# A change to a kernel

A Trainium2 kernel in Tile. Each change is traced through the code before it is run; then its result is given, and at the end why.

## The inputs

From the reference program:

~~~python
kernel_name = 'mk_cond_resid_d1_seqx_r4_d36b50'
def setup_inputs(seed: int=0):
    np.random.seed(seed)
    _w = jnp.asarray
    def _rec_inputs():
        import jax
        import jax.numpy as jnp
        _rk = jax.random.key(seed)
        x = -0.0005207 + 1.001 * jax.random.normal(jax.random.fold_in(_rk, 1), (8, 512, 256), jnp.float32)
        _lenS = 512 - jax.random.randint(jax.random.fold_in(_rk, 7), (8,), 0, max(1, 512 // 4) + 1, jnp.int32)
        _lenS2 = 512 - jax.random.randint(jax.random.fold_in(_rk, 8), (8,), 0, max(1, 512 // 4) + 1, jnp.int32)
        fside_Bx8_0 = jax.random.uniform(jax.random.fold_in(_rk, 11), (8, 8), jnp.float32, 0.0, 0.556406)
        condB_sharedgateprob = jax.random.uniform(jax.random.fold_in(_rk, 12), (8,), jnp.float32, 0.0, 0.794948)
        return (x, fside_Bx8_0, condB_sharedgateprob)
    x, fside_Bx8_0, condB_sharedgateprob = _rec_inputs()
    def _L0_cond_setup():
        import jax, jax.numpy as jnp
        import numpy as np
        E, B, S, D, F = (8, 2, 256, 256, 1024)
        key = jax.random.key(seed)
        ks = jax.random.split(key, 9)
        sc_d = 1.0 / np.sqrt(D)
        sc_f = 1.0 / np.sqrt(F)
        hidden_states = jax.random.normal(ks[0], (B, S, D), dtype=jnp.float32)
        gating_probs = jax.nn.softmax(jax.random.normal(ks[1], (B, E), dtype=jnp.float32), axis=-1)
        shared_gate_prob = jax.nn.sigmoid(jax.random.normal(ks[2], (B, 1), dtype=jnp.float32))
        Wg = jax.random.normal(ks[3], (E, D, F), dtype=jnp.float32) * sc_d
        Wu = jax.random.normal(ks[4], (E, D, F), dtype=jnp.float32) * sc_d
        Wd = jax.random.normal(ks[5], (E, F, D), dtype=jnp.float32) * sc_f
        Sg = jax.random.normal(ks[6], (D, F), dtype=jnp.float32) * sc_d
        Su = jax.random.normal(ks[7], (D, F), dtype=jnp.float32) * sc_d
        Sd = jax.random.normal(ks[8], (F, D), dtype=jnp.float32) * sc_f
        return {'hidden_states': hidden_states, 'gating_probs': gating_probs, 'shared_gate_prob': shared_gate_prob, 'Wg': Wg, 'Wu': Wu, 'Wd': Wd, 'Sg': Sg, 'Su': Su, 'Sd': Sd}
    _L0_cond_all = _L0_cond_setup()
    _L0_cond_in = {k: v for k, v in _L0_cond_all.items() if k in ('Wg', 'Wu', 'Wd', 'Sg', 'Su', 'Sd')}
    del _L0_cond_all
    return {'x': x, 'fside_Bx8_0': fside_Bx8_0, 'condB_sharedgateprob': condB_sharedgateprob, 'L0_cond_Wg': _L0_cond_in['Wg'], 'L0_cond_Wu': _L0_cond_in['Wu'], 'L0_cond_Wd': _L0_cond_in['Wd'], 'L0_cond_Sg': _L0_cond_in['Sg'], 'L0_cond_Su': _L0_cond_in['Su'], 'L0_cond_Sd': _L0_cond_in['Sd']}
~~~

## The kernel

This version passes the check below.

~~~python
from contextlib import ExitStack
import concourse.bass as bass
import concourse.tile as tile
from concourse import mybir
from concourse.bass import ts
from concourse.masks import make_identity
from concourse._compat import with_exitstack
F32 = mybir.dt.float32
AF = mybir.ActivationFunctionType
ALU = mybir.AluOpType
PSUM = bass.MemoryType.PSUM
@with_exitstack
def kernel_body(
    ctx: ExitStack,
    tc: tile.TileContext,
    x: bass.AP,
    gates: bass.AP,
    shared_gate: bass.AP,
    Wg: bass.AP,
    Wu: bass.AP,
    Wd: bass.AP,
    Sg: bass.AP,
    Su: bass.AP,
    Sd: bass.AP,
    out: bass.AP,
):
    nc = tc.nc
    B, S, D = x.shape
    E, _, F = Wg.shape
    P = 128
    NT = S // P
    NE = E + 1
    NI = 4
    GRP = F // (NI * P)
    NH = B // NI
    CI = (0.0, 1.0, -1.0, 2.0)
    PAIRS = ((1, 0), (0, 2), (3, 0), (1, 2), (3, 1), (3, 2))
    OWN = (0, 1, 2, 3)
    const = ctx.enter_context(tc.tile_pool(name="const", bufs=1))
    wpool = ctx.enter_context(tc.tile_pool(name="w", bufs=5))
    atpool = ctx.enter_context(tc.tile_pool(name="at", bufs=3))
    upool = ctx.enter_context(tc.tile_pool(name="u", bufs=3))
    xpool = ctx.enter_context(tc.tile_pool(name="xp", bufs=4))
    vpool = ctx.enter_context(tc.tile_pool(name="v", bufs=3))
    bpool = ctx.enter_context(tc.tile_pool(name="b", bufs=2))
    ppool = ctx.enter_context(tc.tile_pool(name="p", bufs=6))
    ddpool = ctx.enter_context(tc.tile_pool(name="dd", bufs=8))
    hpool = ctx.enter_context(tc.tile_pool(name="h", bufs=11))
    sumpool = ctx.enter_context(tc.tile_pool(name="sum", bufs=8))
    tpool = ctx.enter_context(tc.tile_pool(name="t", bufs=2))
    apool = ctx.enter_context(tc.tile_pool(name="ap", bufs=1))
    zpool = ctx.enter_context(tc.tile_pool(name="z", bufs=6))
    spool = ctx.enter_context(tc.tile_pool(name="s", bufs=4))
    dpool = ctx.enter_context(tc.tile_pool(name="d", bufs=2))
    iopool = ctx.enter_context(tc.tile_pool(name="io", bufs=2))
    dram = ctx.enter_context(
        tc.tile_pool(name="dram", bufs=1, space=bass.MemoryType.DRAM)
    )
    ps_g = ctx.enter_context(tc.tile_pool(name="ps_g", bufs=3, space=PSUM))
    ps_o = ctx.enter_context(tc.tile_pool(name="ps_o", bufs=1, space=PSUM))
    ident = const.tile([P, P], F32, name="ident")
    make_identity(nc, ident)
    gp = nc.gpsimd
    ve = nc.vector
    def weights(e):
        return (Wg[e], Wu[e], Wd[e]) if e < E else (Sg, Su, Sd)
    coef = const.tile([P, NE, B], F32, name="coef")
    gt = const.tile([P, B, E], F32, name="gt")
    sgt = const.tile([P, B], F32, name="sgt")
    def load_gates():
        nc.scalar.dma_start(
            gt.rearrange("p b e -> p (b e)"),
            gates.rearrange("b e -> (b e)").partition_broadcast(P),
        )
        nc.scalar.dma_start(sgt, shared_gate.partition_broadcast(P))
    def make_coef():
        rest = const.tile([P, B], F32, name="rest")
        gp.tensor_scalar(rest, sgt, -1.0, 1.0, ALU.mult, ALU.add)
        for e in range(E):
            gp.tensor_tensor(coef[:, e, :], gt[:, :, e], rest, ALU.mult)
        gp.tensor_copy(coef[:, E, :], sgt)
    scratch = {}
    outgoing = []
    xhub = {}
    xdram = {}
    turned = [False, False]
    po_next = [0]
    held = [False, False]
    def new_po(name, turns=False):
        k = po_next[0]
        if held[k]:
            k = 1 - k
        if not turns:
            po_next[0] = 1 - k
        return ps_o.tile([P, S], F32, tag=f"po{k}", name=name), k
    def load_rows(pool, tag, b):
        rows = []
        for c in range(2):
            t = pool.tile([P, 2, D], F32, tag=tag, name=f"xin{b}_{c}")
            nc.sync.dma_start(
                t, x[b].rearrange("(p t) d -> p t d", t=NT)[:, 2 * c : 2 * c + 2, :]
            )
            rows.append(t)
        return rows
    def load_turned(to, b):
        at = x[b].rearrange("(c r t) d -> r t c d", r=32, t=NT)
        for k in (1, 0):
            for q in range(4):
                nc.sync.dma_start(
                    to[k][ts(q, 32)].rearrange("r (t c d) -> r t c d", t=NT, d=32),
                    at[:, :, :, ts(4 * k + q, 32)],
                )
    def first_products(u, rows):
        xt = xhub[0, 0] = xpool.tile([P, 2, S], F32, tag="x", name="x0_0")
        banks = []
        for k in range(2):
            pt, n = new_po(f"ptx0_0_{k}")
            turned[n] = True
            banks.append(pt)
        for m in range(2):
            u.bank[0, 0, m] = new_bank(u, m, "c00")
        def half(t, c):
            return t.rearrange("d (l t h) -> d l t h", l=4, h=32)[:, :, 2 * c : 2 * c + 2]
        def bring(c, k):
            at = banks[k].rearrange("d (l t h) -> d t h l", l=4, h=32)
            for t in range(2):
                nc.tensor.transpose(at[:, 2 * c + t], rows[c][:, t, ts(k, P)], ident)
            (nc.scalar.copy if k else ve.tensor_copy)(half(xt[:, k], c), half(banks[k], c))
        def product(c, m):
            nc.tensor.matmul(
                half(u.bank[0, 0, m], c), u.raw[0][:, m, 0], half(xt[:, 0], c),
                start=c == 0, stop=True, skip_group_check=True,
            )
        bring(0, 0)
        bring(0, 1)
        product(0, 0)
        bring(1, 0)
        product(0, 1)
        bring(1, 1)
        product(1, 0)
        product(1, 1)
    def turn_x(h, rows):
        for i in range(1, NI):
            xt = xpool.tile([P, 2, S], F32, tag="x", name=f"x{h}_{i}")
            for n_, k in enumerate((1, 0)):
                pt, n = new_po(f"ptx{h}_{i}_{k}")
                at = pt.rearrange("d (l t h) -> d t h l", l=4, h=32)
                for t in range(NT):
                    nc.tensor.transpose(at[:, t], rows[i][t // 2][:, t % 2, ts(k, P)], ident)
                turned[n] = True
                if k == 1:
                    nc.scalar.copy(xt[:, 1], pt)
                else:
                    ve.scalar_tensor_tensor(
                        xt[:, 0], xt[:, 1], -CI[i], pt, ALU.mult, ALU.add
                    )
                if n_ == 1:
                    xhub[h, i] = xt
                yield
    def prepare(h):
        def tile_of(name):
            return iopool.tile([P, 2, S], F32, tag="io", name=f"{name}{h}")
        for i in range(NI):
            to = xdram[h, i] = dram.tile([P, 2, S], F32, tag=f"xd{h}_{i}", name=f"xd{h}_{i}")
            rows = [
                zpool.tile([P, S], F32, tag="z", name=f"xin{i}_{k}_{h}") for k in range(2)
            ]
            load_turned(rows, NI * h + i)
            yield
            yield
            both = tile_of(f"xt{i}_")
            for k in (1, 0):
                ve.transpose(both[:, k], rows[k])
                if k == 0 and CI[i] != 0.0:
                    ve.scalar_tensor_tensor(
                        both[:, 0], both[:, 1], -CI[i], both[:, 0], ALU.mult, ALU.add
                    )
                yield
            yield
            for k in (1, 0):
                nc.sync.dma_start(to[:, k], both[:, k])
            yield
        for p, (i, j) in enumerate(PAIRS):
            d = CI[i] - CI[j]
            to = dram.tile([P, 3, S], F32, tag=f"xs{h}_{p}", name=f"xs{h}_{p}")
            at = {}
            for n in (i, j):
                at[n] = tile_of(f"f{p}_{n}_")
                nc.sync.dma_start(at[n], xdram[h, n])
            yield
            yield
            v, B_i, B_j = at[i][:, 0], at[i][:, 1], at[j][:, 1]
            gp.tensor_tensor(v, v, at[j][:, 0], ALU.subtract)
            if d != 1.0:
                gp.tensor_scalar(v, v, 1.0 / d, 0.0, ALU.mult, ALU.add)
            yield
            gp.tensor_tensor(B_j, v, B_j, ALU.add)
            yield
            gp.tensor_tensor(B_i, v, B_i, ALU.add)
            yield
            yield
            yield
            for k, made in enumerate((v, B_j, B_i)):
                nc.sync.dma_start(to[:, k], made)
            scratch[h, p] = to
            yield
    def load_x(h, i):
        xhub[h, i] = xpool.tile([P, 2, S], F32, tag="x", name=f"x{h}_{i}")
        nc.sync.dma_start(xhub[h, i], xdram[h, i])
    def x_difference(u, p):
        i, j = PAIRS[p]
        if u.n == 0 and p in (3, 4):
            v = iopool.tile([P, 2, S], F32, tag="io", name=f"v{u.name}_{p}")[:, 0]
        else:
            v = vpool.tile([P, S], F32, tag="v", name=f"v{u.name}_{p}")
        if (u.h, p) not in scratch:
            d = CI[i] - CI[j]
            ve.tensor_sub(v, xhub[u.h, i][:, 0], xhub[u.h, j][:, 0])
            if d != 1.0:
                nc.scalar.mul(v, v, 1.0 / d)
        else:
            nc.sync.dma_start(v, scratch[u.h, p][:, 0])
        u.V[p] = v
    def x_sums(u, p):
        i, j = PAIRS[p]
        v = u.V[p]
        b = bpool.tile([P, 2, S], F32, tag="b", name=f"b{u.name}_{p}")
        if (u.h, p) not in scratch:
            ve.tensor_add(b[:, 0], v, xhub[u.h, j][:, 1])
            gp.tensor_tensor(b[:, 1], v, xhub[u.h, i][:, 1], ALU.add)
            scratch[u.h, p] = dram.tile(
                [P, 3, S], F32, tag=f"xs{u.h}_{p}", name=f"xs{u.h}_{p}"
            )
            u.store.append((scratch[u.h, p], v, b))
        else:
            nc.sync.dma_start(b, scratch[u.h, p][:, 1:3])
        u.VB[p] = b
    def store_forms(u):
        for to, v, b in u.store:
            nc.sync.dma_start(to[:, 0], v)
            nc.sync.dma_start(to[:, 1:3], b)
        u.store = []
    def touch_banks():
        banks = [
            pool.tile([P, S], F32, tag=tag, name=f"touch{tag}{k}")
            for pool, tag, n in ((ps_g, "g0", 3), (ps_g, "g1", 3), (ps_o, "po0", 1), (ps_o, "po1", 1))
            for k in range(n)
        ]
        zero = zpool.tile([P, 2 * S], mybir.dt.bfloat16, tag="z", name="zero")[:, :S]
        ve.memset(zero, 0.0)
        warm = const.tile([P, 1], F32, name="warm")
        nc.scalar.activation(warm, ident[:, 0:1], AF.Silu)
        for bank in banks:
            nc.tensor.matmul(bank, zero[:, 0:P], zero, start=True, stop=True)
    class Unit:
        pass
    units = []
    for h in range(NH):
        for e in range(NE):
            for g in range(GRP):
                u = Unit()
                u.n, u.h, u.e, u.g = len(units), h, e, g
                u.opens = e == 0 and g == 0
                u.closes = e == NE - 1 and g == GRP - 1
                u.name = f"{h}_{e}_{g}"
                u.raw, u.at, u.U, u.W, u.V, u.VB = {}, {}, {}, {}, {}, {}
                u.Ps, u.Ds, u.f, u.bank, u.h_ = {}, {}, {}, {}, {}
                u.sg, u.rows, u.cols, u.X, u.store = {}, {}, {}, {}, []
                u.sums = []
                u.ad, u.Ud, u.Wd = {}, {}, {}
                units.append(u)
    def load_w(u, i, queue=nc.sync):
        if i not in u.raw:
            u.raw[i] = wpool.tile([P, 2, 2, P], F32, tag="w", name=f"w{u.name}_{i}")
        t = u.raw[i]
        for m in range(2):
            queue.dma_start(
                t[:, m],
                weights(u.e)[m][:, ts(NI * u.g + i, P)].rearrange(
                    "(k p) f -> p k f", p=P
                ),
            )
    def make_at(u, i):
        raw = u.raw[i]
        if CI[i] == 0.0:
            u.at[i] = raw[:, :, 1]
            return
        t = atpool.tile([P, 2, P], F32, tag="at", name=f"at{u.name}_{i}")
        at_of(t, CI[i], raw[:, :, 0], raw[:, :, 1])
        u.at[i] = t
    def at_of(t, c, a, A):
        if c == -1.0:
            gp.tensor_tensor(t, A, a, ALU.subtract)
        else:
            gp.tensor_tensor(t, a, A, ALU.add)
            if c == 2.0:
                gp.tensor_tensor(t, t, a, ALU.add)
    def w_difference(u, p):
        i, j = PAIRS[p]
        U = upool.tile([P, 2, P], F32, tag="u", name=f"u{u.name}_{p}")
        gp.tensor_tensor(U, u.at[i], u.at[j], ALU.subtract)
        u.U[p] = U
    def w_sums(u, p):
        i, j = PAIRS[p]
        d = CI[i] - CI[j]
        W = bpool.tile([P, 2, 2, P], F32, tag="wb", name=f"wb{u.name}_{p}")
        a = [u.raw[k][:, :, 0] for k in (i, j)]
        if d != 1.0:
            for r in range(2):
                nc.scalar.mul(W[:, r], a[r], d)
                a[r] = W[:, r]
        gp.tensor_tensor(W[:, 0], u.U[p], a[0], ALU.subtract)
        gp.tensor_tensor(W[:, 1], a[1], u.U[p], ALU.subtract)
        u.W[p] = W
    def load_d(u):
        t = dpool.tile([P, NI, D], F32, tag="wd", name=f"wd{u.name}")
        r0 = NI * u.g * P
        nc.sync.dma_start(
            t, weights(u.e)[2][r0 : r0 + NI * P].rearrange("(c p) d -> p c d", p=P)
        )
        u.raw_d = t
    def make_ad(u):
        a, A = u.raw_d[:, :, 0:P], u.raw_d[:, :, P : 2 * P]
        t = dpool.tile([P, NI - 1, P], F32, tag="ad", name=f"ad{u.name}")
        for i in range(NI):
            u.ad[i] = A[:, i]
            if CI[i] != 0.0:
                u.ad[i] = t[:, i - 1]
                at_of(u.ad[i], CI[i], a[:, i], A[:, i])
        u.a2 = dpool.tile([P, NI, P], F32, tag="a2", name=f"a2{u.name}", bufs=1)
        gp.tensor_scalar(u.a2, a, 2.0, 0.0, ALU.mult, ALU.add)
    def d_forms(u, p):
        i, j = PAIRS[p]
        lo, hi = min(i, j), max(i, j)
        U = upool.tile([P, P], F32, tag="ud", name=f"ud{u.name}_{p}", bufs=6)
        gp.tensor_tensor(U, u.ad[i], u.ad[j], ALU.subtract)
        W = upool.tile([P, 2, P], F32, tag="wd", name=f"wd{u.name}_{p}", bufs=6)
        at, d = U.unsqueeze(1).to_broadcast([P, 2, P]), CI[i] - CI[j]
        for c, a in ((2.0, u.a2), (1.0, u.raw_d)):
            if d >= c:
                gp.tensor_tensor(W, at, a[:, lo : hi + 1 : hi - lo, 0:P], ALU.subtract)
                at, d = W, d - c
        u.Ud[p] = U
        u.Wd[p] = {lo: W[:, 0], hi: W[:, 1]}
    def new_bank(u, m, name, spare=False):
        if spare and u.n == 0:
            turned[m] = False
            return ps_o.tile([P, S], F32, tag=f"po{m}", name=f"{name}{m}_{u.name}")
        return ps_g.tile([P, S], F32, tag=f"g{m}", name=f"{name}{m}_{u.name}")
    def finish(u, m, i, j, bank):
        if m == 0:
            s = spool.tile([P, S], F32, tag="sg", name=f"sg{i}{j}_{u.name}")
            nc.scalar.activation(s, bank, AF.Silu)
            u.sg[i, j] = s
        else:
            b = NI * u.h + j
            t = hpool.tile([P, S], F32, tag="h", name=f"h{i}{j}_{u.name}")
            ve.scalar_tensor_tensor(
                t, u.sg[i, j], coef[:, u.e, b : b + 1], bank, ALU.mult, ALU.mult
            )
            u.h_[i, j] = t
    def P_step(u, i, m):
        if (i, i, m) not in u.bank:
            bank = u.bank[i, i, m] = new_bank(u, m, f"c{i}{i}", i == 3)
            nc.tensor.matmul(
                bank, u.raw[i][:, m, 0], xhub[u.h, i][:, 0], start=True, stop=True
            )
        bank = u.bank[i, i, m]
        if i < 3:
            t = ppool.tile([P, S], F32, tag="p", name=f"P{i}{m}_{u.name}")
            nc.scalar.copy(t, bank)
            u.Ps[i, m] = t
        for p, (k, j) in enumerate(PAIRS):
            if max(k, j) == i:
                o = u.Ps[min(k, j), m]
                t = o
                if i < 3:
                    t = zpool.tile([P, S], F32, tag="z", name=f"f{k}{j}{m}_{u.name}")
                if k == i:
                    ve.tensor_sub(t, o, bank)
                else:
                    ve.tensor_sub(t, bank, o)
                u.f[p, m] = t
    def Q_step(u, i, m):
        bank = u.bank[i, i, m]
        nc.tensor.matmul(
            bank, u.at[i][:, m], xhub[u.h, i][:, 1],
            start=False, stop=True, skip_group_check=True,
        )
        t = ddpool.tile([P, S], F32, tag="dd", name=f"D{i}{m}_{u.name}")
        u.Ds[i, m] = t
        if u.n == 0 and m == 1:
            nc.scalar.copy(t, bank)
        finish(u, m, i, i, bank)
        if u.n or m == 0:
            nc.scalar.copy(t, bank)
    def seed(u, p):
        i, j = PAIRS[p]
        for m in range(2):
            u.bank[j, i, m] = new_bank(u, m, f"c{j}{i}")
            nc.scalar.copy(u.bank[j, i, m], u.f[p, m])
    def R1_step(u, p, m):
        i, j = PAIRS[p]
        bank = u.bank[j, i, m]
        nc.tensor.matmul(
            bank, u.U[p][:, m], u.V[p], start=False, stop=True, skip_group_check=True
        )
        other = new_bank(u, m, f"c{i}{j}")
        u.bank[i, j, m] = other
        ve.tensor_sub(other, u.Ds[j, m], bank)
    def R_step(u, p, m, r):
        i, j = PAIRS[p] if r == 0 else PAIRS[p][::-1]
        bank = u.bank[i, j, m]
        nc.tensor.matmul(
            bank, u.W[p][:, r, m], u.VB[p][:, r],
            start=False, stop=True, skip_group_check=True,
        )
        if r == 1:
            ve.tensor_add(bank, bank, u.Ds[j, m])
        finish(u, m, i, j, bank)
    def h_sums(u, p):
        i, j = PAIRS[p]
        if u.n + 1 == len(units):
            return
        u.X[p] = tpool.tile([P, S], F32, tag="t", name=f"X{p}_{u.name}")
        ve.tensor_sub(u.X[p], u.h_[j, i], u.h_[i, j])
        for k, l in ((i, j), (j, i)):
            for which, n in (("rows", k), ("cols", l)):
                u.sums.append((which, n, (k, l)))
    def add_sum(u):
        which, n, at = u.sums.pop(0)
        sums = getattr(u, which)
        first = n not in sums
        if first:
            sums[n] = sumpool.tile([P, S], F32, tag="sum", name=f"{which}{n}_{u.name}")
        gp.tensor_tensor(sums[n], u.h_[n, n] if first else sums[n], u.h_[at], ALU.add)
    def flush_sums(u, which, n):
        while any(w == which and k == n for w, k, _ in u.sums):
            add_sum(u)
    def closes(u):
        return u.n + (2 if u.h + 1 == NH else 1) == len(units) * (u.h + 1) // NH
    def down(u, acc):
        def tile_of(key):
            acc[key] = apool.tile(
                [P, S], F32, tag=f"acc{key[0]}{key[1]}", name=f"acc{key[0]}{key[1]}_{u.h}"
            )
            return acc[key]
        def put(key, bank, s):
            if key not in acc:
                if s == 1.0:
                    nc.scalar.copy(tile_of(key), bank)
                else:
                    nc.scalar.mul(tile_of(key), bank, s)
            elif s == 1.0:
                ve.tensor_add(acc[key], bank, acc[key])
            elif s == -1.0:
                ve.tensor_sub(acc[key], acc[key], bank)
            else:
                ve.scalar_tensor_tensor(acc[key], bank, s, acc[key], ALU.mult, ALU.add)
        def seeded(key, w, b):
            po, k = new_po(f"{key[0]}{key[1]}_{u.name}")
            full = key in acc and not turned[k]
            turned[k] = False
            if full:
                nc.scalar.copy(po, acc[key])
            nc.tensor.matmul(
                po, w, b, start=not full, stop=True, skip_group_check=full
            )
            return po, full
        def carried(key, w, b):
            po, full = seeded(key, w, b)
            if full:
                nc.scalar.copy(acc[key], po)
            else:
                put(key, po, 1.0)
            return po if full else acc[key]
        def single(key, w, b):
            po, k = new_po(f"{key[0]}{key[1]}_{u.name}")
            turned[k] = False
            nc.tensor.matmul(po, w, b, start=True, stop=True)
            return po, k
        def pair(p):
            i, j = PAIRS[p]
            d = CI[i] - CI[j]
            A, k = single(("r", p), u.Wd[p][i], u.h_[i, j])
            put(("B", j), A, 1.0)
            held[k] = True
            yield
            args = u.Wd[p][j], u.h_[j, i]
            if p in OWN and not closes(u):
                carried(("S", p), *args)
            else:
                if p in OWN:
                    o, full = seeded(("S", p), *args)
                    if not full:
                        ve.tensor_add(o, o, acc["S", p])
                else:
                    o, _ = single(("s", p), *args)
                put(("B", i), o, -1.0)
                put(("V", p), o, -1.0)
            yield
            nc.tensor.matmul(
                A, u.Ud[p], u.X[p], start=False, stop=True, skip_group_check=True
            )
            if closes(u):
                ve.tensor_add(A, A, acc["V", p])
                put(("b", i), A, 1.0 / d)
                put(("b", j), A, -1.0 / d)
            else:
                put(("V", p), A, 1.0)
            held[k] = False
            po_next[0] = 1 - k
            yield
        done = {}
        for what in (0, 1, 2, 3, 4, "p0", "q0", 5, "q1", "p1", "q2", "p2", "q3", "p3"):
            if isinstance(what, int):
                yield from pair(what)
                continue
            i = int(what[1])
            if what[0] == "p":
                flush_sums(u, "rows", i)
                done[what] = carried(("b", i), u.raw_d[:, i, 0:P], u.rows[i])
            else:
                flush_sums(u, "cols", i)
                if closes(u):
                    carried(("B", i), u.ad[i], u.cols[i])
                else:
                    po, _ = single(("q", i), u.ad[i], u.cols[i])
                    put(("B", i), po, 1.0)
                done[what] = True
            if closes(u) and f"p{i}" in done and f"q{i}" in done:
                if CI[i] != 0.0:
                    put(("B", i), done[f"p{i}"], -CI[i])
                for r in (0, 1):
                    ends[u.h, i, r] = acc["bB"[r], i]
            yield
    def residual(acc, h):
        for i in range(NI):
            c, b, B = CI[i], acc["b", i], acc["B", i]
            v, A = xhub[h, i][:, 0], xhub[h, i][:, 1]
            for to, x_, s in ((b, v, 1.0), (b, A, c), (B, A, 1.0 + c * c), (B, v, c)):
                if s == 1.0:
                    ve.tensor_add(to, to, x_)
                elif s == -1.0:
                    ve.tensor_sub(to, to, x_)
                elif s != 0.0:
                    ve.scalar_tensor_tensor(to, x_, s, to, ALU.mult, ALU.add)
                else:
                    continue
                yield
    BACK = [(0, 1), (0, 0), (2, 1), (2, 0), (1, 1), (1, 0), (3, 1), (3, 0)]
    backs = {}
    def turn_back(h, i, r):
        if i not in backs:
            backs[i] = iopool.tile([P, S // 32, 2, 32], F32, tag="io", name=f"to{h}_{i}")
        t = backs[i]
        ve.transpose(t[:, :, r], ends.pop((h, i, r)).rearrange("p (c d) -> p c d", d=32))
        if (i, 1 - r) not in BACK[BACK.index((i, r)):]:
            del backs[i]
            at = out[NI * h + i].rearrange("s (k q d) -> q s k d", k=2, d=32)
            for q in range(4):
                outgoing.append((at[q], t[ts(q, 32)]))
    last_rows = {}
    tails = {}
    ended = {}
    end_rows = {}
    def end_step(kind, i):
        if kind == "turn":
            t = iopool.tile([P, 2, S], F32, tag="io", name=f"end{i}")
            for r in range(2):
                ve.transpose(t[:, r], ends.pop((NH - 1, i, r)))
            ended[i] = t
        elif kind == "store":
            to = end_rows[i] = dram.tile([S, D], F32, tag=f"end{i}", name=f"endrows{i}")
            at = to.rearrange("(c r t) d -> r t c d", r=32, t=NT)
            for r in range(2):
                for q in range(4):
                    outgoing.append((
                        at[:, :, :, ts(4 * r + q, 32)],
                        ended[i][ts(q, 32), r].rearrange("r (t c d) -> r t c d", t=NT, d=32),
                    ))
        else:
            at = end_rows[i].rearrange("(p t) d -> p t d", t=NT)
            last_rows[i] = xpool.tile([P, NT, D], F32, tag="x", name=f"endin{i}")
            nc.sync.dma_start(last_rows[i], at)
    def tail(u, i, j, c):
        first = (j, c) not in tails
        if first:
            pool, tag = (ps_g, f"g{c}") if j == 2 else (ps_o, f"po{c}")
            tails[j, c] = pool.tile([P, 2, D], F32, tag=tag, name=f"tail{j}_{c}")
        for t in range(2):
            nc.tensor.matmul(
                tails[j, c][:, t], u.h_[i, j][:, ts(2 * c + t, P)], u.raw_d[:, i],
                start=first and t == 0, stop=True, skip_group_check=True,
            )
    def store_rows(j, c):
        b = NI * (NH - 1) + j
        xr = last_rows[j][:, 2 * c : 2 * c + 2]
        for t in (0, 1) if j == NI - 1 and c == 1 else (slice(0, 2),):
            ve.tensor_add(xr[:, t], tails[j, c][:, t], xr[:, t])
            at = out[b].rearrange("(p c t) d -> p c t d", c=2, t=2)[:, c]
            nc.sync.dma_start(at[:, t], xr[:, t])
    def hub_steps(u):
        crowded = u.opens or u.n + 1 == len(units)
        steps = "Q00 Q01 P10 P11 P20 P21 Q10 Q11 Q20 Q21 P30 P31 R00 "
        for what in (steps + ("R01 Q30 Q31" if crowded else "Q30 R01 Q31")).split():
            yield what[0], int(what[1]), int(what[2])
    def gate_up(u, nxt):
        def differences(p):
            x_difference(u, p)
            w_difference(u, p)
        def sums(p):
            x_sums(u, p)
            w_sums(u, p)
        for p, make in ((0, w_difference), (0, w_sums), (1, w_difference), (1, w_sums)):
            make(u, p)
        if u.n:
            make_at(u, 3)
        w_difference(u, 2)
        ahead = ((0, x_difference), (0, x_sums), (1, x_difference), (1, x_sums), (2, x_difference))
        if u.n:
            for p, make in ahead:
                make(u, p)
        step = 0
        for kind, i, m in hub_steps(u):
            if (kind, i, m) == ("P", 3, 0) and u.n or (kind, i, m) == ("Q", 1, 0) and u.n == 0:
                seed(u, 0)
            if (kind, i, m) == ("P", 3, 0) and u.n == 0:
                seed(u, 1)
            if kind == "Q":
                Q_step(u, i, m)
            elif kind == "P":
                P_step(u, i, m)
                if u.n == 0 and m == 1 and i in (1, 3):
                    for p, make in ahead[:2] if i == 1 else ahead[2:3]:
                        make(u, p)
            else:
                R1_step(u, 0, m)
            step += 1
            if step == 2 and u.n and nxt is not None:
                make_ad(u)
            if step in (3, 5, 7, 9, 11, 13) and u.n and nxt is not None:
                d_forms(u, (step - 3) // 2)
            yield
        if u.n == 0:
            for p, make in ahead[3:]:
                make(u, p)
            make_ad(u)
            for p in range(len(PAIRS)):
                d_forms(u, p)
        for p in range(len(PAIRS)):
            last = p + 1 == len(PAIRS)
            if p + 3 < len(PAIRS):
                differences(p + 3)
            if nxt is not None:
                if p >= 2:
                    load_w(nxt, p - 2)
                    if p < 5:
                        make_at(nxt, p - 2)
            store_forms(u)
            if p == 5 and nxt is not None:
                load_d(nxt)
            if not last and u.n:
                seed(u, p + 1)
            for m in range(2):
                if not last:
                    R1_step(u, p + 1, m)
                elif nxt is not None:
                    P_step(nxt, 0, m)
                yield
                for r in range(2):
                    R_step(u, p, m, r)
                    if m == 1 and r == 1:
                        h_sums(u, p)
                        if u.n == 0 and p + 2 < len(PAIRS):
                            seed(u, p + 2)
                        if p + 2 < len(PAIRS):
                            sums(p + 2)
                    yield
    HUB = "GGD" * 8
    BLOCK = "GGDGGDGGD"
    ORDER = HUB + BLOCK * 6
    FIRST = "TGGTGGTGG" + "G" * 16 + BLOCK * 5
    LAST = HUB + BLOCK + "GGXGGXGGX" * 5 + "X" * 17
    TAILS = [
        tuple(int(n) for n in what)
        for what in (
            "000 100 001 101 200 201 300 301 110 111 010 011 210 211 310 311 "
            "220 020 120 221 021 121 330 030 130 331 031 131 320 321 230 231"
        ).split()
    ]
    END_STEPS = {
        7: (("turn", 0), ("store", 0)), 16: (("turn", 1), ("store", 1)),
        20: (("turn", 2), ("store", 2)), 24: (("turn", 3), ("store", 3)),
        22: (("load", 0),), 31: (("load", 1),), 38: (("load", 2),), 45: (("load", 3),),
    }
    TAKE = 22
    ends = {}
    since_close = 1000
    AHEAD_AT = (8, 11, 14, 17, 20)
    REST_IN, REST_AT = range(11, 16), (7, 13, 19)
    BACK_AT = (6,10,11,13,15,18,20,23)
    HAND = {mybir.EngineType.PE, mybir.EngineType.Pool}
    by_hand = ExitStack()
    by_hand.enter_context(
        tc.manual_schedule(engines=HAND | {mybir.EngineType.Activation})
    )
    load_w(units[0], 0, nc.scalar)
    load_gates()
    touch_banks()
    loaded = []
    for i in range(NI):
        loaded.append(load_rows(hpool, "h", i))
        if i:
            load_w(units[0], i)
    turning = turn_x(0, loaded)
    first_products(units[0], loaded[0])
    for m in range(2):
        P_step(units[0], 0, m)
    load_d(units[0])
    make_coef()
    for i in range(NI):
        make_at(units[0], i)
    behind, acc, ahead = iter(()), {}, prepare(1)
    for u in units:
        final = u.closes
        if u.opens and u.h:
            since_close = 0
        nxt = units[u.n + 1] if u.n + 1 < len(units) else None
        g = gate_up(u, nxt)
        nG = nD = 0
        for what in FIRST if u.n == 0 else LAST if nxt is None else ORDER:
            if what == "G":
                if nG == TAKE:
                    for _ in behind:
                        pass
                    if u.opens:
                        acc = {}
                        rest = residual(acc, u.h)
                    behind = down(u, acc) if nxt is not None else iter(())
                if final and nxt is not None and nG in (18, 21, 24, 27):
                    load_x(u.h + 1, (nG - 18) // 3)
                if nxt is None:
                    for what_, i in END_STEPS.get(nG, ()):
                        end_step(what_, i)
                if outgoing:
                    nc.sync.dma_start(*outgoing.pop(0))
                if nG > TAKE and nG % 2 == 0 and u.sums:
                    add_sum(u)
                for _ in range(2 if u.n and units[u.n - 1].opens else 1):
                    if nG < TAKE and u.n and units[u.n - 1].sums:
                        add_sum(units[u.n - 1])
                next(g)
                nG += 1
            elif what == "T":
                for _ in range(2):
                    next(turning, None)
            elif what == "X":
                i, j, c = TAILS.pop(0)
                tail(u, i, j, c)
                if all(at[1:] != (j, c) for at in TAILS):
                    store_rows(j, c)
            else:
                next(behind, None)
                since_close += 1
                nD += 1
                if u.n >= 2 and nD in AHEAD_AT:
                    next(ahead, None)
                if nD in REST_AT and u.n % (len(units) // NH) in REST_IN:
                    next(rest, None)
                if u.opens and since_close in BACK_AT:
                    turn_back(u.h - 1, *BACK[BACK_AT.index(since_close)])
        for _ in g:
            pass
        if u.closes:
            for _ in ahead:
                pass
        if u.n == 0:
            by_hand.close()
            by_hand.enter_context(tc.manual_schedule(engines=HAND))
        for _ in turning:
            pass
    by_hand.close()
_INS = [
    "x",
    "fside_Bx8_0",
    "condB_sharedgateprob",
    "L0_cond_Wg",
    "L0_cond_Wu",
    "L0_cond_Wd",
    "L0_cond_Sg",
    "L0_cond_Su",
    "L0_cond_Sd",
]
_OUTS = [((8, 512, 256), "float32")]
def kernel(**inputs):
    import numpy as _np
    import concourse.bacc as _bacc
    import concourse.tile as _tile
    from concourse import mybir as _mybir
    from concourse.bass_utils import run_bass_kernel_spmd as _run
    nc = _bacc.Bacc("TRN2", target_bir_lowering=False, num_devices=1)
    arrays, args = {}, []
    for name in _INS:
        a = _np.ascontiguousarray(inputs[name])
        arrays[f"in_{name}_dram"] = a
        args.append(nc.dram_tensor(f"in_{name}_dram", a.shape, _mybir.dt.from_np(a.dtype), kind="ExternalInput").ap())
    for i, (shape, dtype) in enumerate(_OUTS):
        dt = _mybir.dt.from_np(_np.dtype(dtype))
        args.append(nc.dram_tensor(f"out_{i}_dram", shape, dt, kind="ExternalOutput").ap())
    with _tile.TileContext(nc) as tc:
        kernel_body(tc, *args)
    r = _run(nc, [arrays], core_ids=[0])
    got = tuple(r.results[0][f"out_{i}_dram"] for i in range(len(_OUTS)))
    return got[0]
~~~

## The check

Each version is built for the chip and then run in the instruction-level simulator with its race detector on. The run must end, and the outputs must be finite and agree with the reference within bounds. A version can fail by a data race, a semaphore race, a deadlock, NaN or inf, wrong values, a read of memory that it has not written, or a refusal by the build. The simulator fills memory that was never written with NaN and refuses most reads of bytes that still belong to an earlier tile. Tile gives a tile its slot at its first write; tiles of one tag take their slots in the order in which the code first writes them, while other ready work may be reordered; a deadlock over slots is found when the kernel is built.

## Change 1, to the kernel above

~~~diff
--- before.py
+++ after.py
@@ -366,10 +366,13 @@
                 bank, u.raw[i][:, m, 0], xhub[u.h, i][:, 0], start=True, stop=True
             )
         bank = u.bank[i, i, m]
-        if i < 3:
-            t = ppool.tile([P, S], F32, tag="p", name=f"P{i}{m}_{u.name}")
+        if i < 3 or u.n == 0:
+            pool, tag = (ppool, "p") if i < 3 else (sumpool, "sum")
+            t = pool.tile([P, S], F32, tag=tag, name=f"P{i}{m}_{u.name}")
             nc.scalar.copy(t, bank)
             u.Ps[i, m] = t
+            if i == 3:
+                bank = t
         for p, (k, j) in enumerate(PAIRS):
             if max(k, j) == i:
                 o = u.Ps[min(k, j), m]
@@ -522,12 +525,9 @@
                 done[what] = carried(("b", i), u.raw_d[:, i, 0:P], u.rows[i])
             else:
                 flush_sums(u, "cols", i)
-                if closes(u):
-                    carried(("B", i), u.ad[i], u.cols[i])
-                else:
-                    po, _ = single(("q", i), u.ad[i], u.cols[i])
-                    put(("B", i), po, 1.0)
-                done[what] = True
+                po, _ = single(("q", i), u.ad[i], u.cols[i])
+                put(("B", i), po, 1.0)
+                done[what] = po
             if closes(u) and f"p{i}" in done and f"q{i}" in done:
                 if CI[i] != 0.0:
                     put(("B", i), done[f"p{i}"], -CI[i])
@@ -621,7 +621,7 @@
         if u.n:
             for p, make in ahead:
                 make(u, p)
-        step = 0
+        step, first = 0, [("P", 1, 1), ("Q", 2, 1), ("P", 3, 1)]
         for kind, i, m in hub_steps(u):
             if (kind, i, m) == ("P", 3, 0) and u.n or (kind, i, m) == ("Q", 1, 0) and u.n == 0:
                 seed(u, 0)
@@ -631,11 +631,11 @@
                 Q_step(u, i, m)
             elif kind == "P":
                 P_step(u, i, m)
-                if u.n == 0 and m == 1 and i in (1, 3):
-                    for p, make in ahead[:2] if i == 1 else ahead[2:3]:
-                        make(u, p)
             else:
                 R1_step(u, 0, m)
+            if u.n == 0 and (kind, i, m) in first:
+                p, make = ahead[first.index((kind, i, m))]
+                make(u, p)
             step += 1
             if step == 2 and u.n and nxt is not None:
                 make_ad(u)
@@ -698,12 +698,12 @@
     ends = {}
     since_close = 1000
     AHEAD_AT = (8, 11, 14, 17, 20)
-    REST_IN, REST_AT = range(11, 16), (7, 13, 19)
+    REST_IN, REST_AT = range(11, 16), (13, 18, 23)
     BACK_AT = (6,10,11,13,15,18,20,23)
     HAND = {mybir.EngineType.PE, mybir.EngineType.Pool}
     by_hand = ExitStack()
     by_hand.enter_context(
-        tc.manual_schedule(engines=HAND | {mybir.EngineType.Activation})
+        tc.manual_schedule(engines=HAND | {mybir.EngineType.Activation, mybir.EngineType.DVE})
     )
     load_w(units[0], 0, nc.scalar)
     load_gates()
~~~

### Trace

1. The hunks, in order.
- H1, `P_step`: in unit 0, i == 3 also copies its bank into an SBUF tile of `sumpool` tag "sum" (bufs 8, [128,512] f32), and the three subtractions read that tile in place of the bank (po0/po1).
- H2, `down`: the "q" steps always use `single` plus `put(("B", i), po, 1.0)`; `carried(("B", i), ...)` in closing units is gone. Touches po0/po1 and `acc["B", i]`.
- H3/H4, `gate_up`: in unit 0 `ahead[0]` is made after P11, `ahead[1]` after Q21, `ahead[2]` after P31. Tags "v", "b", dram "xs".
- H5: `REST_AT` moves from (7,13,19) to (13,18,23).
- H6: DVE joins the hand-ordered engines for unit 0.

2. H1, operands. `nc.scalar.copy(t, bank)` is PSUM to SBUF on ScalarE. `ve.tensor_sub(t, o, bank)` with k == 3 covers pairs 2, 4, 5, with `o = u.Ps[0/1/2, m]` and `t = o`; both inputs are now SBUF from partition 0, so the same quadrant. `bank = t` rebinds only the local name; `Q_step` reads `u.bank[i, i, m]`, still the PSUM tile, and accumulates with `start=False`. The copy is taken before that matmul in trace order, so the values equal those read before. `u.Ps[3, m]` is never read, since `min(k, j)` is at most 2.

3. H1, slots of "sum". P30 and P31 of unit 0 take two of 8. Their readers are the three subtractions directly after the copy. The first `add_sum` tile of unit 0 comes at `nG > TAKE`, later in every engine's order. Those subtractions need only `Ps` tiles and the copy, so both slots are free before the 8 rows/cols tiles need them.

4. H2, values. Is `acc["B", i]` present? In a closing unit pair 0 puts ("B",0) and ("B",1), pair 1 ("B",2), pair 2 ("B",3), all before "q0". `put` with 1.0 gives `ve.tensor_add(acc[key], bank, acc[key])`, one PSUM input. `carried` produced acc + product; this produces the same sum. `done["q.."]` is used only through `in done`.

5. H2, lifetime of `done["p i"]`, a po tile when `full`. Alternation in a closing unit: pair(4) takes A on bank k, o on 1-k, ends with `po_next[0] = 1 - k`. p0 takes bank a, q0 takes 1-a; `CI[0]` is 0, no read. Pair 5 follows; then q1 bank c, p1 bank 1-c, and `put(("B",1), done["p1"], -1.0)` comes in the same step as p1. q2/p2 and q3/p3 repeat this. `single` and `seeded` both call `new_po` once, so the alternation is unchanged, and each p bank is read before the next `new_po`. Removed with `carried`: two ScalarE copies per q and their dependences on `acc["B", i]`. The add now writes that tile, and `turn_back` and `end_step` read it through `ends` later in trace order.

6. H5, counting. GRP = 1024/512 = 2, NE = 9, NH = 2: 36 units, 18 per half. ORDER holds 8 + 18 = 26 "D", so nD = 13, 18, 23 all occur. Units 11 to 15 give 15 calls of `next(rest)`. Yields: i=0 (c=0): s = 1,0,1,0, two; i=1: 1,1,2,1, four; i=2: 1,-1,2,-1, four; i=3: 1,2,5,2, four. Total 14, within 15. For h=1 these are units 29 to 33, before the closing unit 34 (34+2 = 36).

7. H5, position. TAKE = 22 falls after HUB (16 G, 8 D) and 6 G of the first block: D9 and D10 come before, D11 after nG reaches 22. So nD 13, 18, 23 lie inside `down` of the same unit. `down` has 18 + 8 = 26 yields. D11 to D13 are pair 0; D14 to D16 pair 1; D17, D18 two steps of pair 2; D23 the first step of pair 4. Could a residual add fall between a seed copy `nc.scalar.copy(po, acc[key])` and the write-back `nc.scalar.copy(acc[key], po)`, and be overwritten? Both lie in one call of `carried`, with no yield between. The residual adds touch only "b" and "B" and commute with the puts. The last used call is the second in unit 15; `load_x(u.h + 1, ...)` comes in unit 17, after every read of `xhub[0, i]`.

8. H3/H4, who writes before reads. FIRST = "TGGTGGTGG": each T advances `turning` twice, so x1 exists after T1, x2 after T2, x3 after T3. Crowded steps: Q00 Q01 | P10 P11 | P20 P21 | Q10 Q11 Q20 Q21 P30 P31 R00 R01 Q30 Q31. `x_difference(0)` after P11 reads x1, x0: present. `x_sums(0)` after Q21 reads `u.V[0]`, x0, x1; `u.VB[0]` is first read by `R_step` after the hub. `x_difference(1)` after P31 reads x0, x2; `u.V[1]` is read by `R1_step(u, 1, m)` later. R00 needs `u.V[0]`, written at P11. Order within "v" stays 0,1,2 and within "b" 0,1. `first` here does not clash with the locals of other functions.

9. H3/H4, Pool order. The `gp.tensor_tensor(b[:, 1], ...)` of `x_sums(0)` stays after `w_difference(u, 2)` and before `make_ad`; no other Pool work is traced between P11 and Q21.

10. H6, deadlock question. With PE, Pool, ACT and DVE all in code order, data waits point backwards; a cycle needs a first write whose slot is freed only by a later instruction. Tags written in unit 0:
- "z" (6): `zero`, then f for pairs 0, 1, 3 times two m, six tiles. The sixth reuses `zero`, freed by the touch matmuls. `prepare` starts only at `u.n >= 2`.
- "p" (6): P0, P1, P2 times two.
- g0 (3): c00, c11, c22. `seed(u, 0)` at Q10 needs c00, last read at P20's `tensor_sub` (i < 3 reads banks: pairs with max 0 are none, so c00 ends at Q00's copy). Correction: c00 is free after Q00. `seed(u, 1)` at P30 takes c11's slot, free after Q10. R00's `other`, a DVE write, takes c22's, free after Q20.
- po0/po1: P30 reuses them after x3's evacuation in T3.
- "h" (11): 8 row tiles, then h00 (9th), h11, h22 (11th); h33 reuses rows freed by the transposes.
- "v" (3): v0, v1, v2; pairs 3, 4 use "io"; v5 at p=2 needs v0, whose store is issued at p=0.
- "b" (2): `sums(2)` follows pair 0's `R_step` and its store.
- "h" later: h tiles of pairs are freed by Pool `add_sum` and `down`, which start after nG 22. After pair p the count is 4 + 2(p+1) live at most; pair 3 needs 12 against 11. Is one freed earlier? FIRST: 22 G ends after the hub (16 steps) and pair 0; pair 1 starts at G23, with the "D" steps from after G22+2. h10 and h01 need `down` pair 0 (D1, D2), X0, and four `add_sum` calls at nG 24, 26, 28, 30. The twelfth tile comes in pair 3 (G35 to G40), after those.
- "t" (2): X2 (G34) needs X0, read at D3 (after G30).
The body of `manual_schedule` is not printed.

11. Weighing. No value changes, no read precedes its write, and every slot examined is freed by an earlier instruction. The riskiest new item is DVE in code order in unit 0, where a slot cycle would be refused as a deadlock; the tightest case, the twelfth "h" tile, is closed by `add_sum(u)` at nG 24 to 30 and `down` pair 0. Next is `put(("B", i), done[f"p{i}"], -CI[i])`, closed by its place directly after the p bank is filled. The forecast is a pass.

Verdict before the run: it passes the check (chance of passing: 85 in 100).

### Result

The version deadlocked.

~~~text
DeadlockException: Deadlock detected!
Tile w0_0_1_1_574 (needed by I-575, InstDMACopy from kernel.py::277) is waiting for a slot of tag 'w' of pool 'w' (bufs=5); all of that tag's slots are held by w0_0_0_0_124, w0_0_0_1_157, w0_0_0_2_164, w0_0_0_3_171, w0_0_1_0_520.
Tile wd0_1_0_1153 (needed by I-1154, InstDMACopy from kernel.py::318) is waiting for a slot of tag 'wd' of pool 'd' (bufs=2); all of that tag's slots are held by wd0_0_0_199, wd0_0_1_677.
Tile c021_0_0_0_433 (needed by I-434, InstTensorTensor from kernel.py::413) is waiting for a slot of tag 'g1' of pool 'ps_g' (bufs=3); all of that tag's slots are held by c011_0_0_0_312, c101_0_0_0_362, c201_0_0_0_340.
If the tiles on a line above must be live at the same time, raise bufs= for their tag or give some of them another tag.
  line 811, in kernel: with _tile.TileContext(nc) as tc:
~~~

## Trying a fix

The third line of the message is the cycle. `c021_0_0_0` is c02, m = 1, first written by `ve.tensor_sub(other, ...)` in `R1_step(u, 1, 1)` of unit 0. The three slots of "g1" are held by c01, c10 and c20. c20 is the bank being subtracted; c10 and c01 end in `finish` of `R_step(u, 0, 1, r)`, a DVE instruction traced later. H6 puts DVE in code order, so the subtraction waits for an instruction behind it. At m = 0 the slot is freed by a Silu on ScalarE, so "g0" passes. The slip recurs for every pair before the last. The "w" and "wd" lines are loads stuck behind this. A repair can retire c{i}{j} of the old pair first; moving one step keeps DVE hand-ordered and adds no bank.

~~~diff
--- before.py
+++ after.py
@@ -664,5 +664,8 @@
                 seed(u, p + 1)
             for m in range(2):
-                if not last:
+                late = u.n == 0 and m == 1 and not last
+                if late:
+                    R_step(u, p, m, 0)
+                elif not last:
                     R1_step(u, p + 1, m)
                 elif nxt is not None:
@@ -670,5 +673,8 @@
                 yield
                 for r in range(2):
-                    R_step(u, p, m, r)
+                    if late and r == 0:
+                        R1_step(u, p + 1, m)
+                    else:
+                        R_step(u, p, m, r)
                     if m == 1 and r == 1:
                         h_sums(u, p)
~~~

In unit 0, m = 1, `finish` now releases the pair's r = 0 bank before the next pair's subtraction claims it, so "g1" never needs a fourth slot. The yields stay at 52. One "h" tile per pair comes a step earlier, but the twelfth is still written at nG 39, after the sums at 24 and 26 release h10. X tiles and "b" slots keep their order. The remaining risk is another DVE cycle hidden behind this one, which the recount does not find. Chance of passing: 86 in 100.

The patched version passed the check.

The pass confirms that retiring the r = 0 bank first opens the stalled slot, and that no second deadlock was hidden; the patched version was not run on a chip. It cures the fault. It also moves the m = 1 matmul of `R1_step` behind the old pair's r = 0 matmul on TensorE, although only the subtraction had to move. "One "h" tile per pair" is false: the last pair keeps its order, so it is five. No hunk was tested alone.

## Why change 1 failed

A first write needs a slot that is freed without any later instruction of its own fixed-order engine; the rule comes from the code and the message. Before the change DVE was not hand-ordered, so Tile could issue the ready `finish` ahead of the waiting subtraction. Raising bufs has no room: 3+3+1+1 tiles fill all 8 banks. The Trainium skill, "PSUM — Partial Sum Buffer", gives VectorE a strict FIFO queue.

On a chip. The build stops while the instructions are being ordered, so no program exists and nothing reaches a chip.

The trace in hindsight. Step 10 stated the right test, then listed "g0 (3)" only, stopped at "R00's `other`", and never counted `g1` or the banks that the pair loop writes. It left m = 1 to mirror m = 0, although the `if m == 0` branch of `finish` shows that the two are released by different engines. Step 11 therefore named the wrong tightest case, the twelfth "h" tile. The patched version leaves that tile where it was, and it passes.

Two harmless miscounts: in step 7, `behind` is replaced at the start of the 23rd G, so D11 still belongs to the previous `down`; pair 0 is D12 to D14, D18 opens pair 2 and D23 ends pair 3. In step 10, D3 of unit 0 comes after G28, not G30.

To carry over. When an engine joins a hand-ordered schedule, follow every tag through the whole ordered region, not just those it first-writes, each m branch separately. For each new tile, check that some holder's last use is not later on that same engine, and does not wait for anything later on it.
